# A change to a kernel

A Trainium2 kernel in raw Bass. Each change is traced through the code before it is run; then its result is given, and at the end why.

## The inputs

The reference program's inputs, by name, type and shape:

~~~text
x: float32 [2, 1024, 256]
ctx_1024: float32 [2, 77, 256]
mask_1x1xSxS2_ik0: int32 [1, 1, 1024, 77]
L0_xattn_Wq: float32 [256, 256]
L0_xattn_bq: float32 [256]
L0_xattn_Wk: float32 [256, 256]
L0_xattn_bk: float32 [256]
L0_xattn_Wv: float32 [256, 256]
L0_xattn_bv: float32 [256]
L0_xattn_Wo: float32 [256, 256]
L0_xattn_bo: float32 [256]
L0_ffn_norm_g: float32 [256]
L0_ffn_norm_b: float32 [256]
L0_ffn_slot_g: float32 [256]
L0_ffn_slot_b: float32 [256]
L0_ffn_scale: float32 [1]
L0_ffn_slot_embeds: float32 [16, 64, 256]
L0_ffn_Wg: float32 [16, 256, 512]
L0_ffn_bg: float32 [16, 512]
L0_ffn_Wu: float32 [16, 256, 512]
L0_ffn_bu: float32 [16, 512]
L0_ffn_Wd: float32 [16, 512, 256]
L0_ffn_bd: float32 [16, 256]
L1_xattn_Wq: float32 [256, 256]
L1_xattn_bq: float32 [256]
L1_xattn_Wkv: float32 [256, 512]
L1_xattn_bkv: float32 [512]
L1_xattn_Wproj: float32 [256, 256]
L1_xattn_bproj: float32 [256]
L1_ffn_P_w: float32 [64, 256]
L1_ffn_U1: float32 [12, 64]
L1_ffn_U2: float32 [12, 64]
L1_ffn_U3: float32 [12, 64]
L1_ffn_W1: float32 [12, 1024, 256]
L1_ffn_W2: float32 [12, 256, 1024]
L1_ffn_b2: float32 [12, 256]
~~~

## The kernel

This version passes the check below. Parts that the changes do not touch are left out, as marked.

~~~python
from contextlib import ExitStack, contextmanager
import concourse.bass as bass
from concourse import mybir
ALU = mybir.AluOpType
ACT = mybir.ActivationFunctionType
AX = mybir.AxisListType
F32 = mybir.dt.float32
BF16 = mybir.dt.bfloat16
F16 = mybir.dt.float16
I32 = mybir.dt.int32
U32 = mybir.dt.uint32
P = 128
B = 2
N = 1024
D = 256
KD = D // P
NT = N // P
S2 = 77
H = 16
# ... lines 20 to 22 left out
NG = H // HG
RT = P // NG
HR = RT // DK
BANK = 512
FLAT = H * S2
NCH = -(-FLAT // P)
CHR = [min(P, FLAT - c * P) for c in range(NCH)]
VH = 3
VC = DK + 1
H0 = [min(c * P // S2, H - VH) for c in range(NCH)]
VCH = B * VH * VC
CPB = BANK // VCH
VPARTS = [(P, 0, CPB), (P, CPB, NCH - 1), (CHR[-1], NCH - 1, NCH)]
# ... lines 36 to 41 left out
E1, HID = 12, 1024
TOP = 3
LT = (B * N * TOP + E1 * (P - 1)) // P
# ... lines 45 to 48 left out
HH = HID // 2
KQ = KH // 2
RING = 4
# ... lines 52 to 58 stand in the diff
WH = E1 * KD * HH
ROUTER = D + R * E1
SCALE = 0.25
NEG = -1.0e9
BIG = 3.0e38
def wait(eng, sem, value):
# ... lines 65 to 70 stand in the diff
    return (j, s + n) if s + n < slots else (j + 1, s + n - slots)
def tile_steps(eng, turns, step, slots=2):
    for s in range(slots):
# ... lines 74 to 81 left out
        self.eng, self.sem, self.per_turn = eng, sem, per_turn
# ... lines 83 to 93 left out
def build(nc, t, out):
# ... lines 95 to 108 left out
    def sem(name):
        stack, names = scopes[-1]
        names.append(stack.enter_context(nc.semaphore(name)))
        return names[-1]
    stale = []
    @contextmanager
    def stage():
        scopes.append((ExitStack(), []))
        yield
        for stack, _ in stale:
            stack.close()
        stale[:] = [scopes.pop()]
    def clear_stale(sp):
        for _, names in stale:
            for n in names:
                sp.sem_clear(n)
    with ctx:
        X = sb(ctx, "X", [P, B, NT, D])
        ident = sb(ctx, "ident", [P, P])
        ones = sb(ctx, "ones", [1, P])
        ctxT = sb(ctx, "ctxT", [P, KD, B * S2])
        sel = sb(ctx, "sel", [P, FLAT])
        hmk = sb(ctx, "hmk", [P, HR])
        hmv = sb(ctx, "hmv", [P, NCH * VH])
        shared = sb(ctx, "shared", [P, QUAD * HH + TT * EP])
        def attention_weights(stack, a):
            w = sb(stack, a + "W", [P, 4, KD, D])
# ... lines 136 to 141 left out
        loaded_spread = sem("loaded_spread")
        loaded_rest = sem("loaded_rest")
        loaded_se = sem("loaded_se")
# ... lines 145 to 150 stand in the diff
        stats = sb(ctx, "stats", [P, TT, 6])
        mean = sb(ctx, "mean", [P, TT])
# ... lines 153 to 169 left out
        HT = NT // 2
        def weight(eng, l, w, name, done):
            eng.dma_start(w[:, :, :], t[f"a{l}_{name}" + ("T" if l == 0 else "")].rearrange("(k p) n -> p k n", p=P)
                          ).then_inc(done, 16)
        def column(eng, l, w, name, done):
            eng.dma_start(w[:, :], t[f"a{l}_{name}"]).then_inc(done, 16)
        def bias_row(eng, l, done):
            eng.dma_start(att[l][7][:, :], t[f"a{l}_bv"].rearrange("(a d) -> a d", a=1)).then_inc(done, 16)
        def half_batch(eng, b, h):
            eng.dma_start(X[:, b, h * HT:(h + 1) * HT],
                          t["x"][b].rearrange("(t p) d -> p t d", p=P)[:, h * HT:(h + 1) * HT]
                          ).then_inc(loaded_x[2 * b + h], 16)
        def loads_of_sync(sp, mask_load, bias_load):
# ... lines 183 to 185 left out
            sp.dma_start(ident[:, :], t["c_ident"]).then_inc(loaded_queries, 16)
# ... lines 187 to 192 left out
            for place, n in zip((sgains[:, 0], sgains[:, 1], gains[:, 0], gains[:, 1]), ("m_sg", "m_sb", "m_ng", "m_nb")):
                sp.dma_start(place, t[n]).then_inc(loaded_gains, 16)
# ... lines 195 to 200 left out
        def loads_of_scalar(act):
# ... lines 202 to 207 left out
            act.dma_start(sel[0:S2, :], t["c_sel"]).then_inc(loaded_spread, 16)
            act.dma_start(hmv[:, :], t["c_hmv"]).then_inc(loaded_spread, 16)
# ... lines 210 to 240 left out
        def carve_shared(sizes):
            ends = [sum(sizes[:i + 1]) for i in range(len(sizes))]
            return [shared[:, e - n:e] for e, n in zip(ends, sizes)]
        k1T, k1blk, v1sb, v1blk = carve_shared([KD * B * S2, B * KD * HR * S2, B * H * VC, B * NCH * VH * VC])
# ... lines 245 to 248 left out
        def head_blocks(dve, spread_of, vblk, done):
            for b in range(B):
                for rows, c0, c1 in VPARTS:
                    n = c1 - c0
                    spread = spread_of(rows, c0, n)
                    dve.tensor_tensor(
                        vblk[0:rows, b, c0:c1, :].rearrange("p c (h v) -> p c h v", v=VC),
                        spread.rearrange("p (c b h v) -> p c b h v", b=B, h=VH, v=VC)[:, :, b],
                        hmv[0:rows, c0 * VH:c1 * VH].rearrange("p (c h) -> p c h", h=VH).unsqueeze(3)
                        .to_broadcast([rows, n, VH, VC]), ALU.mult).then_inc(done, 1)
        def key_blocks(dve, kT, kblk, done):
            for b in range(B):
                for m in range(KD):
                    dve.tensor_tensor(
                        kblk[:, b, m], kT[:, m:m + 1, b * S2:(b + 1) * S2].to_broadcast([P, HR, S2]),
                        hmk[:, :].unsqueeze(2).to_broadcast([P, HR, S2]), ALU.mult).then_inc(done, 1)
        def key_products(pe, Wk, place):
            for m in range(KD):
                for k in range(KD):
                    mm = pe.matmul(place(m), Wk[:, k, m * P:(m + 1) * P], ctxT[:, k, :], start=k == 0, stop=k == KD - 1)
            return mm
        def value_products(pe, Wv, bvr, place):
            for b in range(B):
                for k in range(KD):
                    pe.matmul(place(b), ctxT[:, k, b * S2:(b + 1) * S2], Wv[:, k, :], start=k == 0, stop=False)
                mm = pe.matmul(place(b), ones[0:1, 0:S2], bvr[:, :], start=False, stop=True)
            return mm
        def spread_products(pe, vsb, psP):
            for c in range(NCH):
                mm = pe.matmul(psP[0:CHR[c], c // CPB, c % CPB * VCH:(c % CPB + 1) * VCH],
                               sel[0:S2, c * P:c * P + CHR[c]],
                               vsb[0:S2, :, H0[c]:H0[c] + VH, :], start=True, stop=True)
            return mm
# ... lines 282 to 315 left out
        def attention(a, layer, masked, first=False, prefetch=None):
            _, Wk, Wv, Wq, Wo, bkc, bqc, bvr = att[layer]
            st = ExitStack()
            with st:
                bob = sb(st, a + "bob", [P, D])
                if first:
                    kT = sb(st, a + "kT", [P, KD, B * S2])
                    kblk = sb(st, a + "kblk", [P, B, KD, HR, S2])
                    vsb = sb(st, a + "vsb", [P, B, H, VC])
                    vblk = sb(st, a + "vblk", [P, B, NCH, VH * VC])
                else:
                    kT, kblk, vsb, vblk = k1T, k1blk, v1sb, v1blk
# ... lines 328 to 330 left out
                sc = sb(st, a + "sc", [P, B, H, S2])
# ... lines 332 to 337 left out
                if masked:
                    mi = sb(st, a + "mi", [P, NT, S2], I32)
                    cap = sb(st, a + "cap", [P, NT, S2])
                psS = ps(st, a + "psS", [P, NG, BANK])
                psA = ps(st, a + "psA", [P, 2, 2 * P])
                psP = ps(st, a + "psP", [P, 2, BANK])
                psO = ps(st, a + "psO", [P, BANK])
                mask_ld = sem(a + "mask_ld")
                bob_ld = sem(a + "bob_ld")
                kv_mm = sem(a + "kv_mm")
                kv_sb = sem(a + "kv_sb")
                kv_blk = sem(a + "kv_blk")
                cap_step = sem(a + "cap_step")
                if first:
                    x_stat = sem("x_stat")
                def first_stats(dve, b, h):
                    dve.wait_ge(loaded_x[2 * b + h], 16)
                    for j in range(h * HT, (h + 1) * HT):
                        dve.bn_stats(stats[:, b * NT + j, :], X[:, b, j]).then_inc(x_stat, 1)
                def setup(block):
                    begin, end, power = norm_factors(a + "h0_", TT, part=slice(0, HT))
                    @block.sync
                    def _(sp):
# ... lines 361 to 363 left out
                        def bias_load():
                            sp.dma_start(bob[:, :], t[a + "bo"].partition_broadcast(P)).then_inc(bob_ld, 16)
# ... lines 366 to 379 stand in the diff
                        dve.memset(ones[:, :], 1.0).then_inc(ones_ready, 1)
                        dve.memset(vsb[:, :, :, DK:VC], 1.0).then_inc(kv_sb, 1)
                        dve.memset(vblk[:, :, NCH - 1, :], 0.0).then_inc(kv_sb, 1)
                        dve.wait_ge(loaded_keys, 16 * N_KEYS)
                        first_stats(dve, 0, 0)
                        dve.wait_ge(kv_mm, 1)
                        for m in range(KD):
                            dve.tensor_scalar(kT[:, m, :], psA[:, m, 0:B * S2], bkc[:, m:m + 1], SCALE,
                                              ALU.add, ALU.mult).then_inc(kv_sb, 1)
# ... lines 389 to 391 left out
                        dve.wait_ge(kv_sb, 2 + KD)
                        key_blocks(dve, kT, kblk, kv_blk)
                        dve.wait_ge(kv_mm, 2)
                        for b in range(B):
# ... lines 396 to 401 stand in the diff
                        loads_of_scalar(act)
                        act.wait_ge(ones_ready, 1)
                        act.activation(mhalf[0:1, TT - 1:TT], ones[:, 0:1], ACT.Exp)
# ... lines 405 to 410 stand in the diff
                        setup(block)
                xn_ready = sem(a + "xn_ready")
# ... lines 413 to 432 left out
                if first:
                    se_statistics, se_factors, se_power, se_normalise = slot_embeddings()
                    begin, end, power = norm_factors(a + "h1_", TT, part=slice(HT, NT))
                else:
                    begin, end, power = norm_factors(a, TT, part=slice(NT - 2, NT))
                next_begin, next_end, next_power = norm_factors("n0_" if first else "n1_", TT, twice=first,
                                                                part=slice(0, NT - 1))
                with nc.Block() as block:
                    if not first:
                        @block.sync
                        def _(sp):
# ... lines 444 to 456 left out
                    def _(dve):
# ... lines 458 to 464 left out
                        def softmax_in(j, s, u):
                            front.turn(u)
                            raw = psS[:, :, 0:HG * S2].rearrange("p g (h k) -> p g h k", h=HG)
# ... lines 468 to 471 left out
                            for g in range(NG):
                                dve.wait_ge(s_mm, NG * u + g + 1)
                                if masked:
                                    ins = dve.tensor_tensor(rs[:, g], raw[:, g],
                                                            cap[:, j].unsqueeze(1).to_broadcast([P, HG, S2]), ALU.min)
# ... lines 477 to 483 left out
                            ins = dve.tensor_tensor(
                                rs, src, mx[:, s].rearrange("p (g h) -> p g h", g=NG).unsqueeze(3)
                                .to_broadcast([P, NG, HG, S2]), ALU.subtract)
# ... lines 487 to 490 left out
                        def normalise(j, s, u):
                            back.turn(u)
                            dve.wait_ge(pv_mm, u + 1)
                            acc = psO[:, 0:H * VC].rearrange("p (h v) -> p h v", v=VC)
# ... lines 495 to 500 left out
                        def residual(j, s, u):
                            dve.wait_ge(y_mm, u + 1)
                            dve.wait_ge(xb_ready, u + 1)
                            dve.tensor_tensor(X[:, s, j], psP[:, 1, 0:D], X[:, s, j], ALU.add).then_inc(y_done, 1)
# ... lines 505 to 507 left out
                        def step(j, s, v, w, n, a):
                            u = B * j + s
                            softmax_in(j, s, u)
                            if not first and isinstance(j, int) and u == 1:
                                end(dve)
                            if first and isinstance(j, int) and u == 2:
# ... lines 514 to 516 left out
                            if a:
                                norm_in(*after(j, s, 2), u + 2)
                            if w:
                                residual(*before(j, s, 2), u - 2)
# ... lines 521 to 526 stand in the diff
                                begin(dve)
                            if first and isinstance(j, int) and 2 <= u < 2 * B:
# ... lines 529 to 536 stand in the diff
                            begin(dve)
                        else:
                            dve.wait_ge(mask_ld, 16)
# ... lines 540 to 556 left out
                    def _(pool):
                        power(pool)
                        pool.wait_ge(bob_ld, 16)
                        def add_bias(j0, j1):
                            with pool.Fori(j0, j1) as j:
# ... lines 562 to 571 stand in the diff
                        def input_T(j, s, u):
                            act.wait_ge(xT_mm, u + 1)
                            wait(act, q_mm, u - 1)
                            act.activation(xnT[:, s].rearrange("p k n -> p (k n)"), psA[:, 0, :], ACT.Copy
                                           ).then_inc(xT_ready, 1)
# ... lines 577 to 583 left out
                        def exponent(j, s, u):
                            act.wait_ge(s_ready, u + 1)
                            wait(act, pT_mm, 3 * (u - 1))
                            act.activation(pr[:, s, :], sc[:, s].rearrange("p h k -> p (h k)"), ACT.Exp
                                           ).then_inc(p_ready, 1)
                        def probs_T(j, s, u, g):
# ... lines 590 to 593 left out
                            act.activation(pT[:, s, full[0]:full[-1] + 1, :].rearrange("p c n -> p (c n)"),
                                           psP[:, g % 2 if g < 2 else 1, 0:len(full) * P], ACT.Copy).then_inc(pT_ready, 1)
                            for c in cs:
                                if CHR[c] < P:
                                    act.activation(pT[0:CHR[c], s, c, :],
                                                   psP[0:CHR[c], 1, (c - cs[0]) * P:(c - cs[0] + 1) * P],
                                                   ACT.Copy).then_inc(pT_ready, 1)
                        def output_T(j, s, u):
                            act.wait_ge(oT_mm, u + 1)
                            wait(act, y_mm, u - 1)
                            act.activation(oT[:, s].rearrange("p k n -> p (k n)"), psP[:, 0, 0:KD * P], ACT.Copy
# ... lines 605 to 625 stand in the diff
                        U = B * NT
                        probs_T(NT - 1, B - 1, U - 1, 0)
# ... lines 628 to 631 left out
                        if first:
# ... lines 633 to 635 left out
                    def _(pe):
                        EV = [1, 2, 4]
                        def input_T(j, s, u):
                            pe.wait_ge(xn_ready, u + 1)
                            wait(pe, q_ready, u)
                            for k in range(KD):
                                mm = pe.transpose(psA[:, 0, k * P:(k + 1) * P], xn[:, s, k * P:(k + 1) * P], ident[:, :])
                            mm.then_inc(xT_mm, 1)
# ... lines 644 to 650 left out
                        def scores(j, s, u):
                            pe.wait_ge(q_ready, u + 1)
                            wait(pe, s_read, u)
                            for m in range(KD):
                                for g in range(NG):
                                    r = slice(g * RT, (g + 1) * RT)
                                    mm = pe.matmul(psS[:, g, m * HR * S2:(m + 1) * HR * S2], qT[r, s, m, :],
# ... lines 658 to 660 left out
                        def probs_T(j, s, u, g):
# ... lines 662 to 670 left out
                            for c in cs:
                                mm = pe.transpose(psP[0:CHR[c], g if g < 2 else 1, (c - cs[0]) * P:(c - cs[0] + 1) * P],
                                                  pr[:, s, c * P:c * P + CHR[c]], ident[:, :])
                            mm.then_inc(pT_mm, 1)
                        def values(j, s, u, g):
# ... lines 676 to 678 left out
                            for c in PTG[g]:
                                mm = pe.matmul(psO[:, H0[c] * VC:(H0[c] + VH) * VC], pT[0:CHR[c], s, c, :],
# ... lines 681 to 684 left out
                        def output_T(j, s, u, ev):
                            pe.wait_ge(o_ready, u + 1)
                            pe.wait_ge(pT_ready, ev)
                            for k in range(KD):
                                mm = pe.transpose(psP[:, 0, k * P:(k + 1) * P], o[:, s, k * HC:(k + 1) * HC, :],
                                                  ident[:, :])
                            mm.then_inc(oT_mm, 1)
                        def project(j, s, u, ev):
                            if first and isinstance(j, int) and u == 0:
                                pe.wait_ge(loaded_rest, 16 * N_REST)
                            pe.wait_ge(oT_ready, u + 1)
                            pe.wait_ge(pT_ready, ev)
# ... lines 697 to 712 stand in the diff
                                values(*before(j, s, 1), u - 1, 0)
                                probs_T(*before(j, s, 1), u - 1, 2)
                                values(*before(j, s, 1), u - 1, 1)
# ... lines 716 to 725 stand in the diff
                        probs_T(NT - 1, B - 1, U - 1, 1)
                        output_T(NT - 1, 0, U - 2, 4 * (U - 1) + EV[0])
# ... lines 728 to 731 left out
                        project(NT - 1, 0, U - 2, 4 * U)
                        output_T(NT - 1, B - 1, U - 1, 4 * U)
# ... lines 734 to 741 stand in the diff
                L = sb(st, "m_L", [P, B, NT, NS])
                nmax = sb(st, "m_nmax", [P, B, NT])
# ... lines 744 to 760 left out
                with pre:
# ... lines 762 to 766 left out
                    xT = shared[:, 0:2 * KD * P].rearrange("p (s k n) -> p s k n", s=2, k=KD)
# ... lines 768 to 770 left out
                    psT = ps(pre, "m_psT", [P, 2, BANK])
# ... lines 772 to 775 left out
                    quads = [[psC[:, 0:BANK], psC[:, BANK:NS], psT[:, 0, :], psT[:, 1, :]],
                             [psL[:, i, h * BANK:(h + 1) * BANK] for i in range(2) for h in range(2)]]
# ... lines 778 to 807 left out
                    with nc.Block() as block:
                        @block.sync
                        def _(sp):
# ... lines 811 to 816 left out
                        def _(dve):
# ... lines 818 to 864 left out
                            def slots_T(b, h):
                                dve.wait_ge(sl_mm, 2 * b + h + 1)
                                dve.tensor_scalar(slT[:, 1, b, h * BANK:(h + 1) * BANK], slot_banks[1][h],
# ... lines 868 to 907 left out
                        def _(pool):
                            power(pool)
                        @block.tensor
                        def _(pe):
                            def input_T(n):
                                b, j = divmod(n, NT)
                                pe.wait_ge(tn_ready, n + 1)
                                wait(pe, xlT_ready, KD * (n - 1))
                                for k in range(KD):
                                    mm = pe.transpose(psT[:, n % 2, k * P:(k + 1) * P], XL[:, b, j, k * P:(k + 1) * P],
                                                      ident[:, :])
                                mm.then_inc(xlT_mm, 1)
# ... lines 920 to 978 left out
                            for n in range(TT):
                                if n + 1 < TT:
                                    input_T(n + 1)
# ... lines 982 to 1000 left out
                        def _(act):
                            def input_T(n):
                                act.wait_ge(xlT_mm, n + 1)
                                wait(act, l_mm, n - 1)
                                for k in range(KD):
                                    act.activation(xT[:, n % 2, k, :], psT[:, n % 2, k * P:(k + 1) * P], ACT.Identity,
                                                   bias=gains[:, 1, k:k + 1], scale=gains[:, 0, k:k + 1]
                                                   ).then_inc(xlT_ready, 1)
# ... lines 1009 to 1015 left out
                            def exponent(u):
                                act.wait_ge(d_ready, u + 1)
                                act.activation(ed[u % 2], ed[u % 2], ACT.Exp).then_inc(e_ready, 1)
                            def slots_T(b, h):
                                act.wait_ge(sl_mm, 2 * b + h + 1)
                                act.activation(slT[:, 0, b, h * BANK:(h + 1) * BANK], slot_banks[0][h], ACT.Identity,
# ... lines 1022 to 1025 left out
                            input_T(0)
                            for n in range(TT):
                                if n + 1 < TT:
                                    input_T(n + 1)
# ... lines 1030 to 1032 left out
                                if n >= SH_AT:
                                    exponent(n - SH_AT)
                            for u in range(TT):
                                if u >= 2:
                                    exponent(u)
# ... lines 1038 to 1047 left out
                with post:
# ... lines 1049 to 1062 left out
                    kv_mm = sem("m_kv_mm")
                    kv_sb = sem("m_kv_sb")
                    kv_blk = sem("m_kv_blk")
# ... lines 1066 to 1074 left out
                    psE = ps(post, "m_psE", [P, 2, BANK])
                    psQ = ps(post, "m_psQ", [P, 2, BANK])
                    psK = [psG[:, s].rearrange("p i n -> p (i n)") for s in range(B)]
                    psY = psE
                    _, Wk, Wv, _, _, bkc, _, bvr = att[1]
                    with nc.Block() as block:
# ... lines 1081 to 1089 left out
                        def _(sp):
# ... lines 1091 to 1098 left out
                        def _(pe):
# ... lines 1100 to 1117 left out
                            def body(e, q, s):
                                if not (isinstance(e, int) and e == E0 - 1):
                                    gate_up(e + 1, *((q, s + 1) if s + 1 < RING else (q + 1, 0)))
                                down(e, q, s)
                            def weights_T(j, s, u):
                                pe.wait_ge(ec_ready, u + 1)
                                wait(pe, ecT_ready, u - 1)
                                for c in range(CS):
                                    mm = pe.transpose(psK[s][:, c * P:(c + 1) * P], ec[:, s, c * P:(c + 1) * P], ident[:, :])
# ... lines 1127 to 1134 left out
                            def step(j, s, v, n, a):
                                u = B * j + s
                                if n:
                                    weights_T(*after(j, s, 1), u + 1)
                                outputs(j, s, u)
                                if isinstance(j, int) and u == 1:
                                    pe.wait_ge(kv_sb, 2 + KD + B)
                                    spread_products(pe, v1sb, psQ).then_inc(kv_mm, 1)
# ... lines 1143 to 1145 left out
                            key_products(pe, Wk, lambda m: psQ[:, 0, m * D:m * D + B * S2]).then_inc(kv_mm, 1)
                            value_products(pe, Wv, bvr, lambda b: psQ[0:S2, 1, b * D:(b + 1) * D]).then_inc(kv_mm, 1)
                            pe.wait_ge(gu_read, 2 * E0)
                            pe.wait_ge(eo_ready, E0)
                            weights_T(0, 0, 0)
# ... lines 1151 to 1156 stand in the diff
                                for i, dst in enumerate((gt, up)):
                                    dve.wait_ge(gu_mm, 2 * e + i + 1)
# ... lines 1159 to 1173 left out
                            def body(e, q, s):
                                biases(e, s)
                                gated(e, s)
                                if not (isinstance(e, int) and e == 0):
                                    n = RING // 2 * q + s // 2
                                    expert_out(e - 1, n if s % 2 else n - 1, (s - 1) % RING)
                            def keys():
                                dve.wait_ge(loaded_a1, 16 * N_ATT)
                                dve.wait_ge(kv_mm, 1)
                                for m in range(KD):
                                    dve.tensor_scalar(k1T[:, m, :], psQ[:, 0, m * D:m * D + B * S2], bkc[:, m:m + 1], SCALE,
                                                      ALU.add, ALU.mult).then_inc(kv_sb, 1)
                                dve.wait_ge(kv_sb, 2 + KD)
                                key_blocks(dve, k1T, k1blk, kv_blk)
                            def values():
                                dve.wait_ge(kv_mm, 2)
                                for b in range(B):
                                    dve.tensor_copy(v1sb[0:S2, b, :, 0:DK],
                                                    psQ[0:S2, 1, b * D:(b + 1) * D].rearrange("p (h d) -> p h d", h=H)
                                                    ).then_inc(kv_sb, 1)
# ... lines 1194 to 1208 left out
                            def step(j, s, v, n, a):
                                u = B * j + s
                                if n:
                                    weights_T(*after(j, s, 1), u + 1)
                                if isinstance(j, int) and u == TT - 2:
# ... lines 1214 to 1218 left out
                                if isinstance(j, int) and u == 1:
                                    dve.wait_ge(kv_sb, 2 + KD + B)
                                    dve.wait_ge(kv_mm, 3)
                                    head_blocks(dve, lambda rows, c0, n: psQ[0:rows, c0 // CPB,
                                                                             c0 % CPB * VCH:(c0 % CPB + n) * VCH],
                                                v1blk, kv_blk)
                            dve.memset(v1sb[:, :, :, DK:VC], 1.0).then_inc(kv_sb, 1)
                            dve.memset(v1blk[:, :, NCH - 1, :], 0.0).then_inc(kv_sb, 1)
# ... lines 1227 to 1235 left out
                            dve.wait_ge(kv_blk, B * (KD + len(VPARTS)))
                            dve.wait_ge(kv_sb, 2 + KD + B)
                            a1_end(dve)
                        @block.scalar
                        def _(act):
# ... lines 1241 to 1243 left out
                            def exponent(j, s, u):
                                wait(act, ec_mm, u - 1)
                                wait(act, cy_step, u - 1)
                                act.activation(ec[:, s, :], L[:, s, j, :], ACT.Exp, bias=nmax[:, s, bass.ds(j, 1)],
                                               accum_out=den[:, s:s + 1]).then_inc(ec_ready, 1)
                            experts(act, gelu)
                            act.wait_ge(gu_mm, 2 * E0)
                            for s in range(B):
                                exponent(0, s, s)
                            with act.Fori(1, NT) as j:
                                for s in range(B):
                                    exponent(j, s, B * j + s)
                        @block.gpsimd
                        def _(pool):
# ... lines 1258 to 1267 left out
        def top3_mixture(W, W1, W2, Pw, U, w_ld, w1_ld, w2_ld, load_w1_part):
# ... lines 1269 to 1271 left out
            with st:
                wt = sb(st, "f_wt", [P, R, TOP, TT])
                rows = sb(st, "f_rows", [P, TOP, TT], U32)
                toks = sb(st, "f_toks", [P, 2, LT], U32)
                owner = sb(st, "f_owner", [1, 2, LT], I32)
                late = [W[:, c * WH + EARLY * KD * HH:(c + 1) * WH] for c in range(2)]
# ... lines 1278 to 1297 left out
                first = sb(st, "f_first", [P, TT])
                past = sel[:, 0:LT * E1].rearrange("p (i e) -> p i e", e=E1)
                chosen = sel[:, LT * E1:LT * E1 + TT * E1 // 2].bitcast(BF16).rearrange("p (t e) -> p t e", t=TT)
                place = sel[:, LT * E1 + TT * E1:LT * E1 + 2 * TT * E1].rearrange("p (t e) -> p t e", t=TT)
# ... lines 1302 to 1317 left out
                def pick(dve, one, r, h, lo, hi):
                    n = hi - lo
                    z, eq, least = Z[:, r, lo:hi], tmp[:, 0, lo:hi], first[:, lo:hi]
# ... lines 1321 to 1413 left out
                with main:
# ... lines 1415 to 1420 left out
                    ring = shared[:, 0:QUAD * HH].rearrange("p (s h) -> p s h", s=QUAD)
# ... lines 1422 to 1425 left out
                    last = W[:, 0:TT * TOP * D].rearrange("p (i k d) -> p i k d", k=TOP, d=D)
# ... lines 1427 to 1430 left out
                    dwT = shared[:, QUAD * HH:QUAD * HH + TT * EP].rearrange("p (q n) -> p q n", n=P)
                    psT = ps(main, "f1_psT", [P, 2, BANK])
                    psH = ps(main, "f1_psH", [P, 2, HH])
                    psV = ps(main, "f1_psV", [P, 2, HH])
                    psY = ps(main, "f1_psY", [P, 2, BANK])
                    psN, psF, psD, psP, psZ = psV[:, 0, :], psV[:, 1, :], psY[:, 0, :], psY[:, 1, :], psH
# ... lines 1437 to 1454 left out
                    list0_ready = sem("f_list0_ready")
# ... lines 1456 to 1504 left out
                    def route_vector(dve):
# ... lines 1506 to 1534 left out
                        lists(dve, one, psN)
# ... lines 1536 to 1540 left out
                        dve.sem_inc(list0_ready, 1)
                    def route_scalar(act):
# ... lines 1543 to 1548 left out
                        act.activation(PU[:, :, :].rearrange("p k n -> p (k n)"), psP[:, 0:KD * R * E1],
# ... lines 1550 to 1558 left out
                    def route_gpsimd(pool):
# ... lines 1560 to 1564 left out
                        pool.wait_ge(list0_ready, 1)
# ... lines 1566 to 1568 left out
                    def route_tensor(pe):
                        def inputs_T(q):
                            pe.wait_ge(xn_ready, 2 * q + 2)
                            wait(pe, r_xT_ready, q - 1)
                            for s in range(2):
                                for k in range(KD):
                                    mm = pe.transpose(psT[:, q % 2, (KD * s + k) * P:(KD * s + k + 1) * P],
                                                      xn[:, 2 * q + s, k * P:(k + 1) * P], ident[:, :])
                            mm.then_inc(xT_mm, 1)
                        def scores(q):
                            pe.wait_ge(r_xT_ready, q + 1)
                            for s in range(2):
                                b, j = divmod(2 * q + s, NT)
                                for k in range(KD):
# ... lines 1583 to 1596 stand in the diff
                            if q + 2 < TT // 2:
                                inputs_T(q + 2)
                        pe.wait_ge(consts, 2)
                        for b in range(B):
                            mm = count(pe, psN, r_chosen_ready, b * NT, (b + 1) * NT)
# ... lines 1602 to 1606 left out
                    with nc.Block() as block:
                        @block.gpsimd
                        def _(pool):
# ... lines 1610 to 1613 left out
                            def three(u, k):
# ... lines 1615 to 1617 left out
                                fetch(pool, g[u // TT][:, u % GR, k, :], p1_rows[c], rows[:, k, i:i + 1], g_ld[u % GR])
# ... lines 1619 to 1654 left out
                            for i in range(LT - QUAD, LT):
                                scatter(i)
# ... lines 1657 to 1662 stand in the diff
                                for k in range(KD):
                                    mm = pe.transpose(psT[:, i % 2, k * P:(k + 1) * P],
                                                      xg[:, i % QUAD, k * P:(k + 1) * P], ident[:, :])
                                mm.then_inc(xgT_mm, 1)
                            def expand(n):
                                c, i = divmod(n, LT)
                                e = pe.value_load(owner[0:1, 0, i:i + 1], min_val=0, max_val=E1 - 1)
                                if c == 1:
                                    pe.wait_ge(w1_ld[1], e * 16 + 16)
# ... lines 1672 to 1677 left out
                            def turn_weights():
                                pe.wait_ge(dwb_ready, 1)
                                for q in range(TT * EP // P):
                                    mm = pe.transpose(psD[:, q * P:(q + 1) * P],
                                                      dwb[:, q * P // EP:(q + 1) * P // EP, :].rearrange("p t e -> p (t e)"),
                                                      ident[:, :])
# ... lines 1684 to 1691 left out
                            def turn_hidden(m):
                                pe.wait_ge(hg_ld[m % QUAD], 16 * (m // QUAD + 1))
                                wait(pe, hT_ready, m - 1)
                                for k in range(KQ):
                                    mm = pe.transpose(psV[:, m % 2, k * P:(k + 1) * P],
                                                      hg[:, m % QUAD, k * P:(k + 1) * P], ident[:, :])
# ... lines 1698 to 1712 left out
                            pe.wait_ge(w1_ld[0], 16 * E1)
                            turn_tokens(0)
                            pe.wait_ge(owner_ready, 1)
                            for i in range(LT):
# ... lines 1717 to 1719 left out
                                if i == COUNT_AT:
                                    count(pe, psN, chosen_ready, 0, TT).then_inc(count_mm, 1)
# ... lines 1722 to 1727 left out
                            pe.wait_ge(w1_ld[1], 16 * EARLY)
# ... lines 1729 to 1747 left out
                        def _(act):
# ... lines 1749 to 1781 left out
                            for m in range(TILES):
# ... lines 1783 to 1787 left out
                                if 0 <= d < TT // 2 * TOP:
                                    i, k = 2 * (d // TOP) + 1, d % TOP
                                    act.wait_ge(yo_ready, DIAG_AT - 2)
                                    act.activation(diag[:, d, :], ident[:, :], ACT.Copy, scale=wt[:, 1, k, i:i + 1]
# ... lines 1792 to 1797 left out
                        def _(dve):
# ... lines 1799 to 1803 left out
                            one.step(dve.tensor_copy(rows[:, :, :], pki[:, :, :]))
# ... lines 1805 to 1815 left out
                            lists(dve, one, psN)
# ... lines 1817 to 1890 left out
                        def _(sp):
# ... lines 1892 to 1906 left out
                            for i in range(LT):
                                store(i)
                                e = EARLY + (i - TAIL_AT) // 2
                                if i >= TAIL_AT and i % 2 == TAIL_AT % 2 and e < E1:
                                    if e == EARLY:
                                        sp.wait_ge(list_ready, 1)
                                    sp.wait_ge(w1_ld[1], 16 * e)
# ... lines 1914 to 1941 left out
        W = sb(ctx, "W", [P, E1 * KD * HID])
        W1 = [W[:, c * WH:(c + 1) * WH].rearrange("p (e k h) -> p e k h", e=E1, k=KD) for c in range(2)]
        W2 = [W[:, c * WH:(c + 1) * WH].rearrange("p (e k d) -> p e k d", e=E1, k=KQ) for c in range(2)]
        w1_ld = [sem(f"f_w1_ld{c}") for c in range(2)]
        w2_ld = [sem(f"f_w2_ld{c}") for c in range(2)]
        def load_w1_part(sp, c, e):
            sp.dma_start(W1[c][:, e], t["f_W1T"][e][:, c * HH:(c + 1) * HH].rearrange("(k p) h -> p k h", p=P)
                         ).then_inc(w1_ld[c], 16)
# ... lines 1950 to 1961 left out
        for stack, _ in stale:
# ... lines 1963 to 2025 left out
~~~

## The check

Each version is built for the chip and then run in the instruction-level simulator with its race detector on. The run must end, and the outputs must be finite and agree with the reference within bounds. A version can fail by a data race, a semaphore race, a deadlock, NaN or inf, wrong values, a read of memory that it has not written, or a refusal by the build. The simulator fills memory that was never written with NaN and refuses most reads of bytes that still belong to an earlier tile. The race detector takes semaphore waits and drains, with what follows from them, as order. Queue order serves between TensorE's matmuls and transposes, except in the row-tile case below; on another engine it does not order a compute instruction's write after an earlier compute instruction's read, whatever the distance. It also counts as data races, when nothing orders them, two engines on one PSUM bank and 32-partition quadrant, reads included; two matmuls from different row tiles of one tiling mode into one bank and quadrant; and two Pool instructions in which different Q7 cores both read or both write the same 16 partitions, the cores being counted from each operand's start partition. A wait on an engine's compute instruction covers its earlier compute instructions. Most reads of SBUF or PSUM bytes last written under another tensor's name are refused, padding included.

## Change 1, to the kernel above

~~~diff
--- before.py
+++ after.py
@@ -52,7 +52,6 @@
 AR = 4
 GR = 3
 QUAD = 4
-WARM = 6
 TT = B * NT
 EP = 32
 EARLY = 7
@@ -65,6 +64,9 @@
     if isinstance(value, int) and value <= 0:
         return
     eng.wait_ge(sem, value)
+def turn_over(pe, place, rows, n=1):
+    for _ in range(n):
+        pe.matmul(place, rows[:, 0:P], rows[:, 0:BANK], start=True, stop=True)
 def before(j, s, n, slots=2):
     return (j, s - n) if s >= n else (j - 1, s - n + slots)
 def after(j, s, n, slots=2):
@@ -145,6 +147,7 @@
         loaded_gains = sem("loaded_gains")
         loaded_a1 = sem("loaded_a1")
         ones_ready = sem("ones_ready")
+        filler_ready = sem("filler_ready")
         eo_moved = [sem(f"m_eo_moved{i}") for i in range(2)]
         N_KEYS, N_VALUES, N_QUERIES, N_SPREAD, N_REST, N_GAINS, N_ATT = 4, 2, 3, 2, 1, 5, 7
         a1_weights = attention_weights(ctx, "a1_")
@@ -366,14 +369,15 @@
                         loads_of_sync(sp, mask_load, bias_load)
                     @block.tensor
                     def _(pe):
+                        pe.wait_ge(filler_ready, 1)
+                        turn_over(pe, psS[:, 0, :], shared, 2)
                         pe.wait_ge(ones_ready, 1)
                         pe.wait_ge(loaded_keys, 16 * N_KEYS)
                         key_products(pe, Wk, lambda m: psA[:, m, 0:B * S2]).then_inc(kv_mm, 1)
+                        turn_over(pe, psS[:, 0, :], shared, 3)
                         pe.wait_ge(loaded_values, 16 * N_VALUES)
                         value_products(pe, Wv, bvr, lambda b: psO[0:S2, b * D:(b + 1) * D]).then_inc(kv_mm, 1)
-                        pe.wait_ge(loaded_spread, 16 * N_SPREAD)
-                        pe.wait_ge(kv_sb, 2 + KD + B)
-                        spread_products(pe, vsb, psP).then_inc(kv_mm, 1)
+                        turn_over(pe, psS[:, 0, :], shared, 4)
                         pe.wait_ge(loaded_queries, 16 * N_QUERIES)
                     @block.vector
                     def _(dve):
@@ -396,6 +400,7 @@
                             dve.tensor_copy(vsb[0:S2, b, :, 0:DK],
                                             psO[0:S2, b * D:(b + 1) * D].rearrange("p (h d) -> p h d", h=H)).then_inc(kv_sb, 1)
                         dve.wait_ge(kv_blk, KD * B)
+                        dve.wait_ge(kv_sb, 2 + KD + B)
                         end(dve)
                     @block.scalar
                     def _(act):
@@ -405,6 +410,7 @@
                         act.wait_ge(loaded_queries, 16 * N_QUERIES)
                     @block.gpsimd
                     def _(pool):
+                        pool.memset(shared[:, 0:BANK], 1.0).then_inc(filler_ready, 1)
                         power(pool)
                 if first:
                     with nc.Block() as block:
@@ -521,6 +527,7 @@
                                 stat(*before(j, s, 2), u - 2)
                             if first and isinstance(j, int) and u == 0:
                                 dve.wait_ge(loaded_spread, 16 * N_SPREAD)
+                                dve.wait_ge(kv_mm, 3)
                                 head_blocks(dve, lambda rows, c0, n: psP[0:rows, c0 // CPB,
                                                                          c0 % CPB * VCH:(c0 % CPB + n) * VCH], vblk, kv_blk)
                                 dve.wait_ge(x_stat, TT)
@@ -529,8 +536,8 @@
                                 dve.wait_ge(loaded_se, 16)
                                 for c in range((u - 2) * CS // 2, (u - 1) * CS // 2):
                                     se_statistics(dve, c)
-                                if u == 2 * B - 1:
-                                    se_factors(dve)
+                            if first and isinstance(j, int) and j == NT - 1 and s == 0:
+                                se_factors(dve)
                         for s in range(B):
                             norm_in(0, s, s)
                         if not first:
@@ -562,10 +569,9 @@
                                 for s in range(B):
                                     pool.wait_ge(xn_ready, B * j + s + 1)
                                     pool.tensor_tensor(X[:, s, j], X[:, s, j], bob[:, :], ALU.add).then_inc(xb_ready, 1)
-                        add_bias(0, HT)
+                        add_bias(0, NT)
                         if first:
                             se_power(pool)
-                        add_bias(HT, NT)
                         next_power(pool)
                     @block.scalar
                     def _(act):
@@ -605,21 +611,24 @@
                                            ).then_inc(oT_ready, 1)
                         def step(j, s, v, w, n, a):
                             u = B * j + s
+                            if n:
+                                input_T(*after(j, s, 1), u + 1)
                             if v:
                                 probs_T(*before(j, s, 1), u - 1, 0)
                                 probs_T(*before(j, s, 1), u - 1, 1)
-                            if n:
-                                input_T(*after(j, s, 1), u + 1)
                             if w:
                                 output_T(*before(j, s, 2), u - 2)
                             if v:
                                 probs_T(*before(j, s, 1), u - 1, 2)
+                            if not first and v:
+                                exponent(j, s, u)
                             if n:
                                 queries(*after(j, s, 1), u + 1)
+                            if first or not v:
+                                exponent(j, s, u)
                             if first and isinstance(j, int) and j == NT - 1 and s == B - 1:
                                 for c in range(CS // 2):
                                     se_normalise(act, c)
-                            exponent(j, s, u)
                         input_T(0, 0, 0)
                         queries(0, 0, 0)
                         steps(act, step)
@@ -697,16 +706,24 @@
                             for k in range(KD):
                                 mm = pe.matmul(psP[:, 1, 0:D], oT[:, s, k, :], Wo[:, k, :], start=k == 0, stop=k == KD - 1)
                             mm.then_inc(y_mm, 1)
+                        def fill(n=1):
+                            turn_over(pe, psO[:, :], shared if first else sel[0:S2], n)
                         def step(j, s, v, w, n, a):
                             u = B * j + s
+                            if isinstance(j, int) and u == 1 and not first:
+                                fill(2)
                             scores(j, s, u)
+                            if isinstance(j, int) and u == 1:
+                                fill()
+                            if n:
+                                input_T(*after(j, s, 1), u + 1)
+                            if isinstance(j, int) and u == 0:
+                                fill()
                             if first and isinstance(j, int) and u == 1:
                                 pe.wait_ge(kv_blk, B * (KD + len(VPARTS)))
                             if v:
                                 probs_T(*before(j, s, 1), u - 1, 0)
                                 probs_T(*before(j, s, 1), u - 1, 1)
-                            if n:
-                                input_T(*after(j, s, 1), u + 1)
                             if w:
                                 output_T(*before(j, s, 2), u - 2, 4 * (u - 1) + EV[0])
                             if v:
@@ -716,10 +733,15 @@
                                 values(*before(j, s, 1), u - 1, 2)
                             if n:
                                 queries(*after(j, s, 1), u + 1)
+                            if first and isinstance(j, int) and u == 0:
+                                pe.wait_ge(loaded_spread, 16 * N_SPREAD)
+                                spread_products(pe, vsb, psP).then_inc(kv_mm, 1)
                             if w:
                                 project(*before(j, s, 2), u - 2, 4 * u)
                         input_T(0, 0, 0)
+                        fill()
                         queries(0, 0, 0)
+                        fill()
                         steps(pe, step)
                         U = B * NT
                         probs_T(NT - 1, B - 1, U - 1, 0)
@@ -734,8 +756,7 @@
                         pe.wait_ge(y_done, U - 1)
                         project(NT - 1, B - 1, U - 1, 4 * U)
                         pe.wait_ge(s_read, U)
-                        for n in range(WARM):
-                            pe.transpose(psS[:, 0, 0:P], ident[:, :], ident[:, :])
+                        turn_over(pe, psS[:, 0, :], sel[0:S2], 2)
         def soft_mixture():
             st = ExitStack()
             with st:
@@ -1151,6 +1172,8 @@
                             for s in range(2):
                                 pe.wait_ge(eo_moved[s], 32 * (E0 // 2))
                             tile_steps(pe, NT, step)
+                            pe.wait_ge(kv_blk, B * (KD + len(VPARTS)))
+                            turn_over(pe, psQ[:, 0, :], sel[0:S2], 2)
                         @block.vector
                         def _(dve):
                             def biases(e, s):
@@ -1583,14 +1606,14 @@
                                     mm = pe.matmul(psZ[:, b, j * R * E1:(j + 1) * R * E1], xT[:, q % 2, s, k, :], PU[:, k, :],
                                                    start=k == 0, stop=k == KD - 1)
                             mm.then_inc(z_mm, 1)
-                        for n in range(WARM):
-                            pe.transpose(psN[:, 0:P], ident[:, :], ident[:, :])
+                        turn_over(pe, psN, sel[0:S2])
                         inputs_T(0)
                         pe.wait_ge(w_ld, 32)
                         for k in range(KD):
                             mm = pe.matmul(psP[:, k * R * E1:(k + 1) * R * E1], Pw[:, k * P:(k + 1) * P], U[:, :], start=True, stop=True)
                         mm.then_inc(pu_mm, 1)
                         inputs_T(1)
+                        turn_over(pe, psN, sel[0:S2])
                         pe.wait_ge(pu_ready, 1)
                         for q in range(TT // 2):
                             scores(q)
@@ -1657,6 +1680,9 @@
                         @block.tensor
                         def _(pe):
                             route_tensor(pe)
+                            pe.wait_ge(list0_ready, 1)
+                            pe.wait_ge(w1_ld[0], 16 * E1)
+                            turn_over(pe, psN, W, 3)
                             def turn_tokens(i):
                                 pe.wait_ge(xg_ld[i % QUAD], 16 * (i // QUAD + 1))
                                 wait(pe, xT_ready, i - 1)
~~~

### Trace

1. The hunks in order.
- `WARM = 6` goes.
- New `turn_over(pe, place, rows, n)`: n matmuls, stationary `rows[:, 0:128]`, moving `rows[:, 0:512]`, output 512 columns, `start` and `stop` True.
- New semaphore `filler_ready`.
- Setup, PE: fillers of 2, 3 and 4 into `psS[:, 0, :]` from `shared`. The `loaded_spread` and `kv_sb` waits and `spread_products` leave.
- Setup, DVE: waits `kv_sb` 2+KD+B. Setup, Pool: memset of `shared[:, 0:512]`.
- First attention, DVE: `kv_mm` 3 before `head_blocks`; `se_factors` moves from u=3 to j=NT-1, s=0.
- Pool: `add_bias(0, NT)` in one loop, before `se_power`.
- ACT step: `input_T` goes first; `exponent` moves ahead of `queries` when not first and v; `se_normalise` follows `exponent`.
- PE step: fillers into `psO`, `input_T` ahead of `probs_T`, `spread_products` at u=0.
- Tails: fillers into `psS`, `psQ[:, 0, :]`, and `psN` (twice from `sel`, then 3 from `W`).

2. Legality. A filler writes 512 fp32 columns, exactly one bank, which is the limit in the Trainium skill's PSUM page. Contraction is 128 for `shared` and `W`, 77 for `sel[0:S2]`; `sel` has FLAT = 16·77 = 1232 columns, so 0:512 exists. `psN` is `psV[:, 0, :]`, HH = 512 wide. 77 rows need the full-height array, as 128 do, so the fillers introduce no second row tile. The Pool memset targets SBUF.

3. Setup fillers: who writes `shared[:, 0:512]`? `pool.memset(shared[:, 0:BANK], 1.0).then_inc(filler_ready, 1)` does, and PE waits `filler_ready` 1 first. The first attention has its own `kT`, `kblk`, `vsb`, `vblk`, so the carved names are not in use there. `psS` has no other user in setup. The products are 128.0, finite. Pool waits for nothing before the memset, so PE cannot hang on it.

4. The removed setup block. PE waited on `kv_sb` ≥ 6 (two memsets, KD = 2, B = 2). DVE now waits that value itself before setup ends, so `vsb` has landed before the setup block ends and the attention block begins. `loaded_spread` is waited by PE just before the moved `spread_products`. Both dependencies are replaced.

5. Does the moved spread collide in `psP`? VCH = 2·3·17 = 102, CPB = 5, NCH = 10, so it fills banks 0 and 1. At u=0, v and w are false, so no `probs_T`, `output_T` or `project` touches `psP`. At u=1 PE waits `kv_blk` 2·(2+3) = 10 before `probs_T(0)`; that covers all six `head_blocks` reads. DVE reads only after `kv_mm` 3. The only other engine reading either bank that early is DVE itself.

6. Does DVE's `kv_mm` 3 wait close a cycle? PE at u=0: `scores(0)`, `input_T(1)`, filler, `queries(1)`, spread. `input_T(1)` needs `xn_ready` 2, from the DVE prologue `norm_in`, and `q_ready` 1 from ACT's prologue. `queries(1)` follows `xT_ready` 2; ACT now does `input_T(1)` first in step 0. None of these printed waits needs DVE past `softmax_in(0)`. At u=1, `input_T(2)` stands before PE's `kv_blk` wait and needs `xn_ready` 3, which `norm_in(2)` gives in DVE step 0 ahead of `head_blocks`. No cycle.

7. Reordered steps, middle trip u=5. PE: `scores(5)`, `input_T(6)`, `probs_T(4,0)`, `probs_T(4,1)`, and so on. `input_T(6)` needs `xn_ready` 7 (DVE step 4) and `q_ready` 6 (`queries(5)`, ACT step 4). ACT opens with `input_T(6)`, matching PE. `psA` is [P, 2, 256], one 2 KiB bank holding both transposes and queries; is a collision opened? PE's `input_T(6)` waits for `q_ready` 6, after ACT read the preceding queries; the filler between input and queries goes to `psO`. PE's query waits are left out, but their order against `input_T` is unchanged. `xnT[:, s]` reuse keeps `wait(act, q_mm, u - 1)`.

8. Early `exponent(5)` in the second attention waits `s_ready` 6, from `softmax_in(5)`, which needs `scores(5)`, issued first on PE and needing `q_ready` 6, already given in ACT step 4. `pr[:, s]` reuse is guarded by `pT_mm` ≥ 12, the transposes through u=3. `pT_ready` increments keep their order (groups 0, 1, 2), so EV counts hold. At u=0, v is false and `exponent` stays last. At u=15 n is false; nothing waits on a missing input.

9. Fillers in `psO`. They occur in the prologue and at u=0 and u=1 before `values(0)`, the first result put there in this block. DVE's setup reads of `psO` signal `kv_sb` 6, waited before setup ends. The fillers leave written-bits set over the bank; does `values` accumulate on them? Its flags are left out, but every u ≥ 1 already meets bits set by the preceding turn over the same columns, so a fresh start is needed there already. The rest of the bank beyond 272 columns is not output. Source: `shared` from the memset, or `sel` from the DMA that PE waited for at u=0 of the first attention.

10. Pool and slot embeddings. `add_bias(0, NT)` needs `xn_ready` up to 16; `norm_in(15)` is in DVE step 13. `se_factors` runs in step 14, after that, so Pool reaches `se_power` without waiting on anything circular. ACT needs it at u=15, after `exponent(15)`. The last j has a false throughout, so it is peeled and `isinstance(j, int)` holds for s=0. `next_begin` concerns tiles 0..NT-2, whose last residual (u=13) is in step 15, after `se_factors`. The scratch used by `se_factors` is left out; no printed line overwrites it.

11. Tails. The `psS` filler stands after `s_read` U; every DVE read of the scores is done. `psQ` filler: PE waits `kv_blk` 10, the same total DVE waits, covering the last `psQ` reads; DVE needs nothing further from PE for these ten increments.

12. Route: is `sel[0:77, 0:512]` overwritten while PE reads it? LT = 7668//128 = 59, so `past` covers columns 0:708 and does overlap; `chosen` and `place` start at 708. `past` belongs to the lists and is written behind `lists(dve, one, psN)`, which works from the counts. PE issues `count` after both fillers, and a wait on it covers those reads. The body of `lists` is left out; printed calls put it behind the count. The name `sel` stays the last writer's name.

13. `turn_over(pe, psN, W, 3)`: `W[:, 0:512]` is the start of expert 0 of `W1[0]` (1024 columns), loaded by `load_w1_part` and awaited by `w1_ld[0]` 16·E1. PE later waits that same value anyway. `dve.sem_inc(list0_ready, 1)` follows `lists`, and Pool already takes it as completion of the lists, so the DVE reads of `psN` precede. What DVE's lists need from PE, `count` among it, is already issued. The next `psN` use is the count at `COUNT_AT`, on PE's own queue.

14. Weighing: no fault is established. The riskiest access is the route filler reading `sel` under the later `past`; PE's `count` ahead of `lists(dve, one, psN)` closes it. Next is `psP` at u=0, closed by `kv_mm` 3 and `kv_blk` 10. What remains is the left-out lines in and around `lists` and the bodies of the slot-embedding helpers. The forecast is a pass.

Verdict before the run: it passes the check (chance of passing: 80 in 100).

### Result

The version passed the check.

## Why change 1 passed

A near version failed with a data race:

~~~text
RaceCondition: Single-core race (core 0)
READ(sel) without proper synchronization with prior op WRITE(sel) that updates loaded_spread to 16, but this READ only waited on loaded_spread >= 0. The prior op is SDMA packets on HWDGE queue of Activation (qActDynamicHW) engines 0,1,2,3,4,5,6,7,8,9,10 (#6 on engine 0).
Prior Instruction I-150 : ACT DMACopy out=[dt.float32@sel_set:[[1232, 77], [1, 1232]]] in=[dt.float32@in_c_sel_set:[[1232, 77], [1, 1232]]] queue=qActDynamicHW mode=Copy oob_is_err=True cce_op=AluOpType.bypass single_packet=False ant_dge_precooked=True  update:S[loaded_spread]+=16
[cut]
~~~

From that version to this one:

~~~diff
--- before.py
+++ after.py
@@ -708,5 +708,5 @@
                             mm.then_inc(y_mm, 1)
                         def fill(n=1):
-                            turn_over(pe, psO[:, :], sel[0:S2], n)
+                            turn_over(pe, psO[:, :], shared if first else sel[0:S2], n)
                         def step(j, s, v, w, n, a):
                             u = B * j + s
~~~

The fragile place is the operand of `fill`. Change 1 removes PE's `loaded_spread` wait from setup and puts it at u=0 of the first attention, just before `spread_products`. Yet `fill()` runs earlier: after `input_T(0, 0, 0)`, after `queries(0, 0, 0)`, and inside step u=0 before that wait.

The near version read `sel[0:S2]` there in both attentions. Its message reports the unordered read: the write is the ACT DMA I-150 into `sel`, which updates `loaded_spread` to 16, and the read had "only waited on loaded_spread >= 0". The printed part of the message does not name the reading instruction; it is likely the first prologue filler.

The one differing line, `shared if first else sel[0:S2]`, removes that read. In the first attention the source is `shared[:, 0:BANK]`, written by the Pool memset and awaited by PE with `pe.wait_ge(filler_ready, 1)` in setup. In the second attention `sel` is safe, because PE passed `pe.wait_ge(loaded_spread, 16 * N_SPREAD)`, that is 32, at u=0 of the first attention.

The deciding rule comes from the message, and the Trainium skill's DMA page agrees: only the full completion count shows that the data has landed. A discarded product does not excuse the unordered read.

The trace in hindsight. The forecast was right. Steps 3 and 9 decided it: step 3 pairs the memset of `shared` with `filler_ready`, and step 9 gives `sel` to the second attention, after the `loaded_spread` wait. One detail of step 12 is false: `chosen` starts at column 708, but `place` starts at LT·E1 + TT·E1 = 708 + 192 = 900. Both lie beyond the 512 columns that the filler reads, so the step's conclusion stands. Step 14 ranked the route filler and `psP` as riskiest and passed over the `fill` source, where the near version broke.

Steps 12 and 13 rest on left-out lines in and around `lists`, step 10 on the slot-embedding helpers, and step 7 on left-out query waits. Step 2's claim about 77 rows and the array height was not drawn from a printed line. The pass settles these doubts for the simulator only; a chip was not run.

To carry over. When a change moves a DMA wait later on an engine and also adds filler matmuls, check every filler's source against the waits that engine has already passed at that point, even if the product is thrown away.
